# A change to a kernel

A Trainium2 kernel in raw Bass. Each change is traced through the code before it is run; then its result is given, and at the end why.

## The inputs

From the reference program:

~~~python
kernel_name = 'mk_macaron_d1_jaxref_r8_198225'
_drawn_inputs = setup_inputs
def setup_inputs(seed: int=0):
    np.random.seed(seed)
    _w = jnp.asarray
    def _L0_attn_setup():
        import jax, jax.numpy as jnp
        import numpy as np
        EMBED = 128
        HEADS = 16
        HEAD_DIM = EMBED // HEADS
        key = jax.random.key(seed)
        k1, k2, k3, k4, k5 = jax.random.split(key, 5)
        scale = 1.0 / np.sqrt(EMBED)
        return {'x': jax.random.normal(k1, (4, 256, EMBED), dtype=jnp.float32), 'qkv_w': jax.random.uniform(k2, (3 * EMBED, EMBED), minval=-scale, maxval=scale, dtype=jnp.float32), 'qkv_b': jax.random.uniform(k3, (3 * EMBED,), minval=-scale, maxval=scale, dtype=jnp.float32), 'out_w': jax.random.uniform(k4, (EMBED, EMBED), minval=-scale, maxval=scale, dtype=jnp.float32), 'out_b': jax.random.uniform(k5, (EMBED,), minval=-scale, maxval=scale, dtype=jnp.float32)}
    _L0_attn_in = _L0_attn_setup()
    def _L0_ffn_setup():
        import jax, jax.numpy as jnp
        import numpy as np
        DIM = 128
        HIDDEN = 384
        SCALE = 1.0 / 127.0
        def _dequant(w_int, dtype):
            return w_int.astype(dtype) * jnp.asarray(SCALE, dtype)
        key = jax.random.key(seed)
        k_x, k_g, k_u, k_d = jax.random.split(key, 4)
        x = jax.random.normal(k_x, (4, 256, DIM), dtype=jnp.float32)
        w_gate = jax.random.randint(k_g, (HIDDEN, DIM), -127, 128, dtype=jnp.int32)
        w_up = jax.random.randint(k_u, (HIDDEN, DIM), -127, 128, dtype=jnp.int32)
        w_down = jax.random.randint(k_d, (DIM, HIDDEN), -127, 128, dtype=jnp.int32)
        return {'x': x, 'w_gate': w_gate, 'w_up': w_up, 'w_down': w_down}
    _L0_ffn_in = _L0_ffn_setup()
    _d = {'L0_attn_x': _L0_attn_in['x'], 'L0_attn_qkv_w': _L0_attn_in['qkv_w'], 'L0_attn_qkv_b': _L0_attn_in['qkv_b'], 'L0_attn_out_w': _L0_attn_in['out_w'], 'L0_attn_out_b': _L0_attn_in['out_b'], 'L0_ffn_w_gate': _L0_ffn_in['w_gate'], 'L0_ffn_w_up': _L0_ffn_in['w_up'], 'L0_ffn_w_down': _L0_ffn_in['w_down']}
    _x0 = _d['L0_attn_x']
    _d['L0_attn_x'] = jax.random.normal(jax.random.fold_in(jax.random.key(seed), 1), (4, 1024, 128), dtype=_x0.dtype)
    del _x0
    return _d
def setup_inputs(seed=0):
    import zlib
    import numpy as np
    out = dict(_drawn_inputs(seed))
    spreads = {}
    factors = {'L0_attn_qkv_w': 8.0, 'L0_attn_qkv_b': 8.0, 'L0_attn_out_w': 8.0, 'L0_attn_out_b': 64.0}
    for name, (base, spread) in spreads.items():
        noise = np.random.default_rng([zlib.crc32(name.encode()), seed]).standard_normal(out[name].shape)
        drawn = base * np.exp(spread * noise) if base else spread * noise
        out[name] = jnp.asarray(drawn.astype(out[name].dtype))
    for name, factor in factors.items():
        out[name] = (out[name] * factor).astype(out[name].dtype)
    return out
~~~

## The kernel

This version passes the check below.

~~~python
from contextlib import ExitStack
import concourse.bass as bass
from concourse import mybir
ALU = mybir.AluOpType
ACT = mybir.ActivationFunctionType
AX = mybir.AxisListType
F32 = mybir.dt.float32
BF16 = mybir.dt.bfloat16
I32 = mybir.dt.int32
P = 128
BATCH, SEQ, DIM = 4, 1024, 128
HEADS = 16
DH = DIM // HEADS
HID = 384
SCALE_INT8 = 1.0 / 127.0
SCALE_QK = float(DH) ** -0.5
EPS = 1e-5
ROWS = BATCH * SEQ
TILES = ROWS // P
BLK = 512
BT = BLK // P
NBLK = ROWS // BLK
CH = HID // P
GH = 4
BG = HEADS // GH
GROUPS = BATCH * BG
UQ = 512
KT = SEQ // P
STEPS = KT
LEAD = 3
O_STEP = 2
M_STEP = 6
PARTS = 3
QK_ROWS = PARTS * PARTS * DH
ALL_ROWS = QK_ROWS + PARTS
NBUF = 2
VW = 32
LOADS = 1 + PARTS
def past(count):
    return not isinstance(count, int) or count > 0
def run_blocks(eng, step, after_first=None, before_last=None):
    step(0, 0, 0)
    if after_first:
        after_first()
    step(1, 1, 0)
    with eng.Fori(1, NBLK // 2 - 1) as i:
        step(2 * i, 0, i)
        step(2 * i + 1, 1, i)
    if before_last:
        before_last()
    step(NBLK - 2, 0, NBLK // 2 - 1)
    step(NBLK - 1, 1, NBLK // 2 - 1)
def run_groups(eng, step):
    step(0, 0, 0)
    step(1, 1, 0)
    with eng.Fori(1, GROUPS // NBUF - 1) as i:
        for k in range(NBUF):
            step(i * NBUF + k, k, i)
    step(GROUPS - 2, 0, GROUPS // NBUF - 1)
    step(GROUPS - 1, 1, GROUPS // NBUF - 1)
def macaron(nc, x_in, wqkv_t, qk_b, v_b, wo_t, out_b, wg_t, wu_t, wd_t, out):
    with ExitStack() as ctx:
        def sb(name, shape, dt):
            return ctx.enter_context(nc.sbuf_tensor(name, shape, dt))
        def psum(name, shape):
            return ctx.enter_context(nc.psum_tensor(name, shape, F32))
        def sem(name):
            return ctx.enter_context(nc.semaphore(name))
        q_scr = nc.dram_tensor("q_parts_scratch", [GROUPS, PARTS, DH, GH, SEQ], BF16).ap()
        k_scr = nc.dram_tensor("k_parts_scratch", [GROUPS, PARTS, DH, GH, SEQ], BF16).ap()
        x = sb("x", [P, TILES, DIM], F32)
        stats = sb("stats", [P, TILES, 6], F32)
        mean = sb("mean", [P, TILES], F32)
        rstd = sb("rstd", [P, TILES], F32)
        ln_a = sb("ln_a", [P, TILES], F32)
        ln_b = sb("ln_b", [P, TILES], F32)
        ln_d = sb("ln_d", [P, TILES], F32)
        ln_c = sb("ln_c", [P, TILES], F32)
        eps = sb("eps", [P, 1], F32)
        xn = sb("xn", [P, 2, BT, DIM], F32)
        xT = sb("xT", [P, 2, BLK], F32)
        wi = sb("wi", [P, 3, HID], I32)
        w_gate = sb("w_gate", [P, HID], F32)
        w_up = sb("w_up", [P, HID], F32)
        w_down = sb("w_down", [P, CH, DIM], F32)
        w_qkv = sb("w_qkv", [P, 3 * DIM], F32)
        w_out = sb("w_out", [P, DIM], F32)
        b_qk = sb("b_qk", [P, 2], F32)
        b_v = sb("b_v", [P, 1], F32)
        b_out = sb("b_out", [P, DIM], F32)
        ident = sb("ident", [P, P], F32)
        ident_b = sb("ident_b", [P, P], BF16)
        silu = sb("silu", [P, CH, BLK], F32)
        hid = sb("hid", [P, 2, CH, BLK], F32)
        parts = sb("parts", [P, BATCH, 2, PARTS, SEQ], BF16)
        resid = sb("resid", [P, 2, 2, BLK], F32)
        v_all = sb("v_all", [P, GROUPS, KT, GH * DH], F32)
        v_stage = sb("v_stage", [P, NBUF, KT, GH, VW], F32)
        q_stack = sb("q_stack", [P, NBUF, GH, SEQ], BF16)
        k_stack = sb("k_stack", [P, NBUF, GH, SEQ], BF16)
        probs = sb("probs", [P, 2, GH, UQ], F32)
        nmax = sb("nmax", [P, 2, GH, BT], F32)
        zero = sb("zero", [P, 1], F32)
        m_res = sb("m_res", [P, GH, BT], F32)
        m_parts = sb("m_parts", [P, 2, GH, PARTS, BT], BF16)
        m_rows = sb("m_rows", [2 * PARTS * BT, 2, 2, P], BF16)
        o_sb = sb("o_sb", [P, UQ], F32)
        o_inv = sb("o_inv", [P, BT, GH], F32)
        att = (parts[:, 0:2].rearrange("p b t i r -> p (b t i r)").bitcast(F32)[:, 0:ROWS]
               .rearrange("p (g k e) -> p g k e", g=GROUPS, k=KT))
        att_stage = sb("att_stage", [P, 2, BT, DIM], F32)
        attT = sb("attT", [P, 2, BLK], F32)
        def block_part(b, par, t, i):
            return parts[:, bass.ds(b, 1), t, i, par * BLK:(par + 1) * BLK].rearrange("p o r -> p (o r)")
        ps_a = [psum(f"ps_a{h}", [P, 2, 512]) for h in range(2)]
        ps_b = [psum(f"ps_b{h}", [P, 512]) for h in range(2)]
        ps_o = psum("ps_o", [P, 512])
        ps_m = psum("ps_m", [P, 512])
        gate_bank = [ps_a[0][:, 0, :], ps_a[1][:, 0, :], ps_b[0][:, :]]
        up_bank = [ps_a[0][:, 1, :], ps_a[1][:, 1, :], ps_b[1][:, :]]
        q_bank = [ps_a[0][:, 0, :], ps_a[0][:, 1, :]]
        k_bank = [ps_a[1][:, 0, :], ps_a[1][:, 1, :]]
        v_bank = [ps_b[0][:, :], ps_b[1][:, :]]
        m_psum = ps_m[:, :].bitcast(BF16)[0:2 * PARTS * BT, 0:2 * P]
        o_psum = ps_m[:, :].rearrange("p (q h c) -> p q h c", q=BT, h=GH)
        x_loaded = [sem(f"x_loaded{i}") for i in range(2)]
        ffn_w_loaded = sem("ffn_w_loaded")
        attn_w_loaded = sem("attn_w_loaded")
        consts_set = sem("consts_set")
        zeroed = sem("zeroed")
        weights_ready = sem("weights_ready")
        stats_done = sem("stats_done")
        ln_chain = sem("ln_chain")
        var_ready = sem("var_ready")
        std_ready = sem("std_ready")
        xn_ready = sem("xn_ready")
        xT_done = sem("xT_done")
        xT_copied = sem("xT_copied")
        gate_done = sem("gate_done")
        up_done = sem("up_done")
        silu_done = sem("silu_done")
        hid_done = sem("hid_done")
        down_done = sem("down_done")
        res_done = sem("res_done")
        q_done = sem("q_done")
        k_done = sem("k_done")
        v_done = sem("v_done")
        v_copied = sem("v_copied")
        hi_done = sem("hi_done")
        resid_done = sem("resid_done")
        q_mid_done = sem("q_mid_done")
        k_mid_done = sem("k_mid_done")
        q_low_done = sem("q_low_done")
        k_low_done = sem("k_low_done")
        stored = sem("stored")
        qk_loaded = [sem(f"qk_loaded{i}") for i in range(NBUF)]
        v_staged = sem("v_staged")
        a_ready = sem("a_ready")
        max_done = sem("max_done")
        split_chain = sem("split_chain")
        m_split = sem("m_split")
        m_transposed = sem("m_transposed")
        m_rows_ready = sem("m_rows_ready")
        m_loaded = [sem(f"m_loaded{i}") for i in range(2)]
        s_ready = sem("s_ready")
        exp_done = sem("exp_done")
        pv_done = sem("pv_done")
        o_copied = sem("o_copied")
        o_transposed = sem("o_transposed")
        inv_done = sem("inv_done")
        rows_written = sem("rows_written")
        bias_added = sem("bias_added")
        staged = sem("staged")
        attT_done = sem("attT_done")
        attT_copied = sem("attT_copied")
        proj_done = sem("proj_done")
        proj_added = sem("proj_added")
        out_stored = sem("out_stored")
        block = ctx.enter_context(nc.Block())
        @block.sync
        def _(sp):
            x_t = x_in.rearrange("(t p) d -> p t d", p=P)
            for b in range(BATCH):
                sp.dma_start(x[:, KT * b:KT * (b + 1), :],
                             x_t[:, KT * b:KT * (b + 1), :]).then_inc(x_loaded[min(b, 1)], 16)
            def store(b):
                for t, scr, ready in ((0, q_scr, q_low_done), (1, k_scr, k_low_done)):
                    sp.wait_ge(ready, 2 * b + 2)
                    for i in range(PARTS):
                        dst = scr[bass.ds(BG * b, BG), i].rearrange("g d h t -> g (d h) t")
                        sp.dma_start(dst, parts[:, bass.ds(b, 1), t, i, :].rearrange("p o r -> p (o r)"))\
                            .then_inc(stored, 16)
            def load_stacks(g, c):
                k_parts = k_scr[bass.ds(g, 1)].rearrange("o i d h t -> o (i d) (h t)")
                sp.dma_start(k_stack[0:QK_ROWS, c, :, :],
                             k_parts.broadcast_to((PARTS, PARTS * DH, GH * SEQ))).then_inc(qk_loaded[c], 16)
                for i in range(PARTS):
                    lo = i * PARTS * DH
                    q_part = q_scr[bass.ds(g, 1), i].rearrange("o d h t -> o d (h t)")
                    sp.dma_start(q_stack[lo:lo + PARTS * DH, c, :, :],
                                 q_part.broadcast_to((PARTS, DH, GH * SEQ))).then_inc(qk_loaded[c], 16)
            store(0)
            sp.wait_ge(stored, 16 * 2 * PARTS)
            sp.wait_ge(zeroed, 1)
            load_stacks(0, 0)
            with sp.Fori(1, BATCH) as b:
                store(b)
            sp.wait_ge(stored, 16 * 2 * PARTS * BATCH)
            load_stacks(1, 1)
            def load_max(v, half, c):
                sp.wait_ge(m_rows_ready, v + 1)
                for h in range(GH):
                    dst = q_stack[QK_ROWS:ALL_ROWS, c, h, half * UQ:(half + 1) * UQ]
                    lo = h % 2 * PARTS * BT
                    sp.dma_start(dst.rearrange("i (t q) -> i t q", t=BT),
                                 m_rows[lo:lo + PARTS * BT, half, h // 2, :]).then_inc(m_loaded[half], 16)
            load_max(0, 0, 0)
            def group(g, c, i):
                load_max(2 * g + 1, 1, c)
                if not (isinstance(g, int) and g == GROUPS - 1):
                    load_max(2 * g + 2, 0, 1 - c)
                if not (isinstance(g, int) and g + NBUF >= GROUPS):
                    sp.wait_ge(s_ready, GH * STEPS * 2 * (g + 1))
                    load_stacks(g + NBUF, c)
            run_groups(sp, group)
            out_t = out.rearrange("(t p) d -> p t d", p=P)
            def write(n, par, b):
                sp.wait_ge(res_done, NBLK + n + 1)
                sp.dma_start(out_t[:, bass.ds(BT * n, BT), :],
                             x[:, bass.ds(BT * n, BT), :]).then_inc(out_stored, 16)
            run_blocks(sp, write)
            sp.wait_ge(out_stored, 16 * NBLK)
        @block.gpsimd
        def _(pool):
            pool.memset(ident[:], 0.0).then_inc(split_chain, 1)
            pool.memset(ident_b[:], 0.0).then_inc(split_chain, 1)
            pool.wait_ge(split_chain, 2)
            pool.affine_select(out=ident[:], in_=ident[:], compare_op=ALU.not_equal, fill=1.0, base=0,
                               pattern=[[-1, P]], channel_multiplier=1)
            pool.affine_select(out=ident_b[:], in_=ident_b[:], compare_op=ALU.not_equal, fill=1.0, base=0,
                               pattern=[[-1, P]], channel_multiplier=1).then_inc(consts_set, 1)
            pool.memset(v_stage[:], 0.0).then_inc(split_chain, 1)
            pool.wait_ge(split_chain, 3)
            pool.memset(v_stage[:, :, :, :, DH:DH + 1], 1.0)
            pool.memset(q_stack[:], 0.0)
            pool.memset(zero[:, :], 0.0)
            pool.memset(k_stack[:], 1.0).then_inc(zeroed, 1)
            def split_block(n, par, b):
                pool.wait_ge(resid_done, 2 * n + 2)
                pool.tensor_tensor(block_part(b, par, 1, 1), resid[:, par, 1, :],
                                   zero[:, :].broadcast_to((P, BLK)), ALU.add).then_inc(k_mid_done, 1)
                pool.wait_ge(k_mid_done, n + 1)
                pool.tensor_tensor(block_part(b, par, 1, 2), resid[:, par, 1, :], block_part(b, par, 1, 1),
                                   ALU.subtract).then_inc(k_low_done, 1)
            pool.wait_ge(zeroed, 1)
            run_blocks(pool, split_block)
            def stage_v(g, c):
                if past(g - NBUF + 1):
                    pool.wait_ge(pv_done, 2 * STEPS * (g - NBUF + 1))
                pool.tensor_tensor(v_stage[:, c, :, :, 0:DH],
                                   v_all[:, bass.ds(g, 1), :, :].rearrange("p o k (h d) -> p (o k) h d", h=GH),
                                   zero[:, :].unsqueeze(2).unsqueeze(3).broadcast_to((P, KT, GH, DH)),
                                   ALU.add).then_inc(v_staged, 1)
            def split_max(v, half):
                m, hi, mid, low = (nmax[:, half], m_parts[:, half, :, 0, :], m_parts[:, half, :, 1, :],
                                   m_parts[:, half, :, 2, :])
                pool.wait_ge(max_done, GH * BT * (v + 1))
                if past(v - 1):
                    pool.wait_ge(m_transposed, v - 1)
                z = zero[:, :].unsqueeze(2).broadcast_to((P, GH, BT))
                pool.tensor_tensor(hi, m, z, ALU.add).then_inc(split_chain, 1)
                pool.wait_ge(split_chain, 3 * v + 4)
                pool.tensor_tensor(m_res[:], m, hi, ALU.subtract).then_inc(split_chain, 1)
                pool.wait_ge(split_chain, 3 * v + 5)
                pool.tensor_tensor(mid, m_res[:], z, ALU.add).then_inc(split_chain, 1)
                pool.wait_ge(split_chain, 3 * v + 6)
                pool.tensor_tensor(low, m_res[:], mid, ALU.subtract).then_inc(m_split, 1)
            pool.wait_ge(v_copied, NBLK)
            stage_v(0, 0)
            split_max(0, 0)
            def group(g, c, i):
                last = isinstance(g, int) and g == GROUPS - 1
                if not last:
                    stage_v(g + 1, 1 - c)
                split_max(2 * g + 1, 1)
                if not last:
                    split_max(2 * g + 2, 0)
            pool.wait_ge(xn_ready, 2 * NBLK)
            pool.wait_ge(attn_w_loaded, 16 * 5)
            pool.tensor_tensor(x[:], x[:], b_out[:, :].unsqueeze(1).broadcast_to((P, TILES, DIM)),
                               ALU.add).then_inc(bias_added, 1)
            run_groups(pool, group)
        @block.scalar
        def _(act):
            act.dma_start(wi[:, 0, :], wg_t).then_inc(ffn_w_loaded, 16)
            act.dma_start(wi[:, 1, :], wu_t).then_inc(ffn_w_loaded, 16)
            act.dma_start(wi[:, 2, :].rearrange("p (c d) -> p c d", c=CH),
                          wd_t.rearrange("(c p) d -> p c d", p=P)).then_inc(ffn_w_loaded, 16)
            def load_attention_weights():
                act.dma_start(w_qkv[:, :], wqkv_t).then_inc(attn_w_loaded, 16)
                act.dma_start(w_out[:, :], wo_t).then_inc(attn_w_loaded, 16)
                act.dma_start(b_qk[:, :], qk_b).then_inc(attn_w_loaded, 16)
                act.dma_start(b_v[:, :], v_b.rearrange("(p o) -> p o", o=1)).then_inc(attn_w_loaded, 16)
                act.dma_start(b_out[:, :], out_b.rearrange("(o d) -> o d", o=1)
                              .broadcast_to((P, DIM))).then_inc(attn_w_loaded, 16)
            def std(k, lo, hi):
                act.wait_ge(var_ready, k + 1)
                act.activation(rstd[:, lo:hi], ln_a[:, lo:hi], ACT.Sqrt, bias=eps[:, 0:1]).then_inc(std_ready, 1)
            def copy_xT(L, par):
                act.wait_ge(xT_done, L + 1)
                act.copy(xT[:, par, :], ps_m[:, :]).then_inc(xT_copied, 1)
            def ffn(f0, l0, after_first=None):
                def step(n, par, b):
                    f = f0 + n
                    for c in range(CH):
                        if c == CH - 1 and not (isinstance(n, int) and n == NBLK - 1):
                            copy_xT(l0 + n + 1, 1 - par)
                        act.wait_ge(gate_done, CH * f + c + 1)
                        if past(CH * f + c + 1 - CH):
                            act.wait_ge(hid_done, CH * f + c + 1 - CH)
                        act.activation(silu[:, c, :], gate_bank[c], ACT.Silu).then_inc(silu_done, 1)
                run_blocks(act, step, after_first)
            std(0, 0, KT)
            copy_xT(0, 0)
            load_attention_weights()
            ffn(0, 0, lambda: std(1, KT, TILES))
            std(2, 0, TILES - BT)
            copy_xT(NBLK, 0)
            std(3, TILES - BT, TILES)
            def qkv_step(n, par, b):
                for t, bank, done in ((0, q_bank[par], q_done), (1, k_bank[par], k_done)):
                    act.wait_ge(done, n + 1)
                    act.activation(block_part(b, par, t, 0), bank, ACT.Identity,
                                   bias=b_qk[:, t:t + 1]).then_inc(hi_done, 1)
                if not (isinstance(n, int) and n == NBLK - 1):
                    copy_xT(NBLK + n + 1, 1 - par)
                v_dst = v_all[:, bass.ds(BG * b, BG), par * BT:(par + 1) * BT, :].rearrange("p g t e -> p t g e")
                act.wait_ge(v_done, n + 1)
                act.copy(v_dst, v_bank[par].rearrange("p (t g e) -> p t g e", t=BT, g=BG)).then_inc(v_copied, 1)
            act.wait_ge(attn_w_loaded, 16 * 5)
            run_blocks(act, qkv_step)
            def unit(u, half):
                for s in range(STEPS):
                    g = STEPS * u + s
                    if s == 1 and past(u):
                        copy_o(u - 1)
                    for h in range(GH):
                        act.wait_ge(s_ready, GH * g + h + 1)
                        if h == 0 and past(g - 1):
                            act.wait_ge(pv_done, g - 1)
                        act.activation(probs[:, s % 2, h, :], ps_b[h % 2][:, :], ACT.Exp,
                                       scale=SCALE_QK).then_inc(exp_done, 1)
            def copy_o(u):
                act.wait_ge(pv_done, STEPS * (u + 1))
                if past(u):
                    act.wait_ge(o_transposed, u)
                act.copy(o_sb[:, :], ps_o[:, :]).then_inc(o_copied, 1)
            for half in range(2):
                unit(half, half)
            with act.Fori(1, GROUPS) as g:
                for half in range(2):
                    unit(2 * g + half, half)
            copy_o(2 * GROUPS - 1)
            def stage(n, par, b):
                if past(n - 1):
                    act.wait_ge(attT_done, n - 1)
                act.copy(att_stage[:, par, :, :].rearrange("p t (g e) -> p t g e", g=BG),
                         att[:, bass.ds(BG * b, BG), par * BT:(par + 1) * BT, :]
                         .rearrange("p g t e -> p t g e")).then_inc(staged, 1)
            def proj_step(n, par, b):
                if not (isinstance(n, int) and n == NBLK - 1):
                    stage(n + 1, 1 - par, b + par)
                act.wait_ge(attT_done, n + 1)
                if past(n - 1):
                    act.wait_ge(proj_done, n - 1)
                act.activation(attT[:, par, :], ps_b[par][:, :], ACT.Identity,
                               bias=b_v[:, 0:1]).then_inc(attT_copied, 1)
            act.wait_ge(rows_written, 2 * GROUPS)
            stage(0, 0, 0)
            run_blocks(act, proj_step)
            std(4, 0, TILES - 2 * BT)
            copy_xT(2 * NBLK, 0)
            std(5, TILES - 2 * BT, TILES)
            ffn(NBLK, 2 * NBLK)
        @block.vector
        def _(dve):
            dve.memset(eps[:, :], EPS).then_inc(consts_set, 1)
            chain = [0]
            def link(ins):
                chain[0] += 1
                ins.then_inc(ln_chain, 1)
                dve.wait_ge(ln_chain, chain[0])
            def variance(lo, hi):
                t = slice(lo, hi)
                mean_e, ss_e, mean_o, ss_o = stats[:, t, 1], stats[:, t, 2], stats[:, t, 4], stats[:, t, 5]
                dve.tensor_tensor(ln_c[:, t], ss_e, ss_o, ALU.add)
                dve.tensor_tensor(ln_d[:, t], mean_e, mean_o, ALU.add)
                link(dve.tensor_tensor(ln_a[:, t], mean_e, mean_o, ALU.subtract))
                dve.tensor_scalar(mean[:, t], ln_d[:, t], 0.5, None, ALU.mult)
                link(dve.scalar_tensor_tensor(ln_b[:, t], ln_a[:, t], 0.25, ln_a[:, t], ALU.mult, ALU.mult))
                dve.scalar_tensor_tensor(ln_a[:, t], ln_c[:, t], 1.0 / DIM, ln_b[:, t], ALU.mult,
                                         ALU.add).then_inc(var_ready, 1)
            def inverse(k, lo, hi):
                dve.wait_ge(std_ready, k + 1)
                link(dve.reciprocal(rstd[:, lo:hi], rstd[:, lo:hi]))
            def norm(n, L, par):
                if past(L - 1):
                    dve.wait_ge(xT_done, L - 1)
                for j in range(BT):
                    t = BT * n + j
                    ins = dve.tensor_scalar(xn[:, par, j, :],
                                            x[:, bass.ds(t, 1), :].rearrange("p o d -> p (o d)"),
                                            mean[:, bass.ds(t, 1)], rstd[:, bass.ds(t, 1)],
                                            ALU.subtract, ALU.mult)
                ins.then_inc(xn_ready, 1)
            def block_stats(n):
                for j in range(BT):
                    t = BT * n + j
                    ins = dve.bn_stats(stats[:, bass.ds(t, 1), :].rearrange("p o s -> p (o s)"),
                                       x[:, bass.ds(t, 1), :].rearrange("p o d -> p (o d)"))
                return ins
            def ffn(f0, l0, with_stats):
                def residual(n):
                    f = f0 + n
                    rows = x[:, bass.ds(BT * n, BT), :].rearrange("p t d -> p (t d)")
                    dve.wait_ge(down_done, f + 1)
                    dve.scalar_tensor_tensor(rows, ps_o[:, :], 0.5, rows, ALU.mult, ALU.add).then_inc(res_done, 1)
                    if with_stats:
                        dve.wait_ge(res_done, f + 1)
                        block_stats(n).then_inc(stats_done, 1)
                def step(n, par, b):
                    f = f0 + n
                    for c in range(CH):
                        dve.wait_ge(silu_done, CH * f + c + 1)
                        dve.wait_ge(up_done, CH * f + c + 1)
                        dve.tensor_tensor(hid[:, par, c, :], up_bank[c], silu[:, c, :],
                                          ALU.mult).then_inc(hid_done, 1)
                        if c == 0 and past(n):
                            residual(n - 1)
                    if f0 == 0 and isinstance(n, int) and n == 0:
                        inverse(1, KT, TILES)
                    if not (isinstance(n, int) and n >= NBLK - 2):
                        norm(n + 2, l0 + n + 2, par)
                return step, residual
            def x_stats(first, blocks):
                for n in blocks:
                    ins = block_stats(n)
                link(ins)
            dve.wait_ge(x_loaded[0], 16)
            x_stats(0, range(2))
            variance(0, KT)
            dve.wait_ge(ffn_w_loaded, 16 * 3)
            dve.tensor_scalar(w_gate[:, :], wi[:, 0, :], SCALE_INT8, None, ALU.mult)
            dve.tensor_scalar(w_up[:, :], wi[:, 1, :], SCALE_INT8, None, ALU.mult)
            dve.tensor_scalar(w_down[:, :, :].rearrange("p c d -> p (c d)"), wi[:, 2, :], SCALE_INT8, None,
                              ALU.mult).then_inc(weights_ready, 1)
            inverse(0, 0, KT)
            norm(0, 0, 0)
            norm(1, 1, 1)
            dve.wait_ge(x_loaded[1], 16 * (BATCH - 1))
            x_stats(1, range(2, NBLK))
            variance(KT, TILES)
            step, residual = ffn(0, 0, True)
            run_blocks(dve, step)
            dve.wait_ge(stats_done, NBLK - 1)
            variance(0, TILES - BT)
            inverse(2, 0, TILES - BT)
            norm(0, NBLK, 0)
            residual(NBLK - 1)
            dve.wait_ge(stats_done, NBLK)
            variance(TILES - BT, TILES)
            inverse(3, TILES - BT, TILES)
            norm(1, NBLK + 1, 1)
            def qkv_step(n, par, b):
                for t, bank in ((0, q_bank[par]), (1, k_bank[par])):
                    dve.wait_ge(hi_done, 2 * n + t + 1)
                    if t == 1 and past(n - 1):
                        dve.wait_ge(k_low_done, n - 1)
                    dve.scalar_tensor_tensor(resid[:, par, t, :], bank, b_qk[:, t:t + 1],
                                             block_part(b, par, t, 0), ALU.add,
                                             ALU.subtract).then_inc(resid_done, 1)
                dve.wait_ge(resid_done, 2 * n + 1)
                dve.tensor_copy(block_part(b, par, 0, 1), resid[:, par, 0, :]).then_inc(q_mid_done, 1)
                if not (isinstance(n, int) and n >= NBLK - 2):
                    norm(n + 2, NBLK + n + 2, par)
                dve.wait_ge(q_mid_done, n + 1)
                dve.tensor_tensor(block_part(b, par, 0, 2), resid[:, par, 0, :], block_part(b, par, 0, 1),
                                  ALU.subtract).then_inc(q_low_done, 1)
            dve.wait_ge(attn_w_loaded, 16 * 5)
            run_blocks(dve, qkv_step)
            def maxima(v, half, s):
                if s == 0 and past(v - 1):
                    dve.wait_ge(m_split, v - 1)
                for j in range(2):
                    h, t = 2 * (s % 2) + j, s // 2
                    dve.wait_ge(a_ready, 2 * (STEPS * v + s) + j + 1)
                    dve.tensor_reduce(nmax[:, half, h, t:t + 1], ps_a[j][:, :, :], AX.XY, ALU.max,
                                      negate=True).then_inc(max_done, 1)
            def read_max(v, v_group, v_half):
                dve.wait_ge(m_transposed, v + 1)
                if past(v_group):
                    dve.wait_ge(m_loaded[v_half], 16 * GH * v_group)
                dve.tensor_copy(m_rows[:, v_half, :, :].rearrange("p h q -> p (h q)"), m_psum).then_inc(m_rows_ready, 1)
            def write_rows(w, w_group, w_half):
                dve.wait_ge(o_transposed, w + 1)
                dve.reciprocal(o_inv[:, :, :], o_psum[:, :, :, DH]).then_inc(inv_done, 1)
                dve.wait_ge(inv_done, w + 1)
                dst = att[:, bass.ds(w_group, 1), w_half * BT:(w_half + 1) * BT, :]
                dve.tensor_tensor(dst.rearrange("p o q (h e) -> p (o q) h e", h=GH), o_psum[:, :, :, 0:DH],
                                  o_inv[:, :, :].unsqueeze(3).broadcast_to((P, BT, GH, DH)),
                                  ALU.mult).then_inc(rows_written, 1)
            for s in range(STEPS):
                maxima(0, 0, s)
            for s in range(LEAD):
                maxima(1, 1, s)
            read_max(0, 0, 0)
            def group(g):
                last = isinstance(g, int) and g == GROUPS - 1
                for half in range(2):
                    u = 2 * g + half
                    for s in range(STEPS):
                        if s + LEAD < STEPS:
                            if not (last and half == 1):
                                maxima(u + 1, 1 - half, s + LEAD)
                        elif not last:
                            maxima(u + 2, half, s + LEAD - STEPS)
                        if s == O_STEP and not (isinstance(g, int) and u == 0):
                            write_rows(u - 1, g + half - 1, 1 - half)
                        if s == M_STEP and not (last and half == 1):
                            read_max(u + 1, g + half, 1 - half)
            group(0)
            with dve.Fori(1, GROUPS - 1) as g:
                group(g)
            group(GROUPS - 1)
            write_rows(2 * GROUPS - 1, GROUPS - 1, 1)
            def proj_step(n, par, b):
                rows = x[:, bass.ds(BT * n, BT), :].rearrange("p t d -> p (t d)")
                dve.wait_ge(proj_done, n + 1)
                dve.tensor_tensor(rows, ps_a[par][:, 0, :], rows, ALU.add).then_inc(proj_added, 1)
                dve.wait_ge(proj_added, n + 1)
                block_stats(n).then_inc(stats_done, 1)
            def first_variance():
                dve.wait_ge(stats_done, 2 * NBLK - 2)
                variance(0, TILES - 2 * BT)
            dve.wait_ge(bias_added, 1)
            run_blocks(dve, proj_step, before_last=first_variance)
            inverse(4, 0, TILES - 2 * BT)
            norm(0, 2 * NBLK, 0)
            norm(1, 2 * NBLK + 1, 1)
            dve.wait_ge(stats_done, 2 * NBLK)
            variance(TILES - 2 * BT, TILES)
            inverse(5, TILES - 2 * BT, TILES)
            step, residual = ffn(NBLK, 2 * NBLK, False)
            run_blocks(dve, step)
            residual(NBLK - 1)
        @block.tensor
        def _(pe):
            def transpose_xn(L, par):
                pe.wait_ge(xn_ready, L + 1)
                if past(L):
                    pe.wait_ge(xT_copied, L)
                for j in range(BT):
                    mm = pe.transpose(ps_m[:, j * P:(j + 1) * P], xn[:, par, j, :], ident[:, :])
                mm.then_inc(xT_done, 1)
            def ffn(f0, l0):
                def hidden(n, par, c):
                    f = f0 + n
                    free = CH * f + c + 1 - CH
                    if c == 0:
                        pe.wait_ge(xT_copied, l0 + n + 1)
                    if past(free):
                        pe.wait_ge(silu_done, free)
                    pe.matmul(gate_bank[c], w_gate[:, c * P:(c + 1) * P], xT[:, par, :],
                              start=True, stop=True).then_inc(gate_done, 1)
                    if past(free):
                        pe.wait_ge(hid_done, free)
                    pe.matmul(up_bank[c], w_up[:, c * P:(c + 1) * P], xT[:, par, :],
                              start=True, stop=True).then_inc(up_done, 1)
                def down(n, par):
                    f = f0 + n
                    pe.wait_ge(hid_done, CH * (f + 1))
                    if past(f):
                        pe.wait_ge(res_done, f)
                    for j in range(BT):
                        for c in range(CH):
                            mm = pe.matmul(ps_o[:, j * P:(j + 1) * P], hid[:, par, c, j * P:(j + 1) * P],
                                           w_down[:, c, :], start=(c == 0), stop=(c == CH - 1))
                    mm.then_inc(down_done, 1)
                def step(n, par, b):
                    hidden(n, par, 0)
                    if past(n):
                        down(n - 1, 1 - par)
                    hidden(n, par, 1)
                    if not (isinstance(n, int) and n == NBLK - 1):
                        transpose_xn(l0 + n + 1, 1 - par)
                    hidden(n, par, 2)
                run_blocks(pe, step)
                down(NBLK - 1, 1)
            pe.wait_ge(consts_set, 2)
            transpose_xn(0, 0)
            pe.wait_ge(weights_ready, 1)
            ffn(0, 0)
            transpose_xn(NBLK, 0)
            def qkv_step(n, par, b):
                pe.wait_ge(xT_copied, NBLK + n + 1)
                if past(n - 1):
                    pe.wait_ge(resid_done, 2 * (n - 1))
                pe.matmul(q_bank[par], w_qkv[:, 0:DIM], xT[:, par, :], start=True, stop=True).then_inc(q_done, 1)
                pe.matmul(k_bank[par], w_qkv[:, DIM:2 * DIM], xT[:, par, :],
                          start=True, stop=True).then_inc(k_done, 1)
                if not (isinstance(n, int) and n == NBLK - 1):
                    transpose_xn(NBLK + n + 1, 1 - par)
                if past(n - 1):
                    pe.wait_ge(v_copied, n - 1)
                for j in range(BT):
                    mm = pe.matmul(v_bank[par][:, j * P:(j + 1) * P], xT[:, par, j * P:(j + 1) * P],
                                   w_qkv[:, 2 * DIM:3 * DIM], start=True, stop=True)
                mm.then_inc(v_done, 1)
            pe.wait_ge(attn_w_loaded, 16 * 5)
            run_blocks(pe, qkv_step)
            def scores_a(v, c, half, s, j, kh):
                h, q0 = 2 * (s % 2) + j, half * UQ + s // 2 * P
                index = 2 * (STEPS * v + s) + j
                if kh == 0 and past(index - 1):
                    pe.wait_ge(max_done, index - 1)
                mm = pe.matmul(ps_a[j][:, kh, :], q_stack[0:QK_ROWS, c, h, q0:q0 + P],
                               k_stack[0:QK_ROWS, c, h, kh * 512:(kh + 1) * 512], start=True, stop=True)
                if kh == 1:
                    mm.then_inc(a_ready, 1)
            def scores_b(u, c, half, s, h):
                index = GH * (STEPS * u + s) + h
                if past(index - 1):
                    pe.wait_ge(exp_done, index - 1)
                pe.matmul(ps_b[h % 2][:, :], k_stack[0:ALL_ROWS, c, h, s * P:(s + 1) * P],
                          q_stack[0:ALL_ROWS, c, h, half * UQ:(half + 1) * UQ],
                          start=True, stop=True).then_inc(s_ready, 1)
            def pv(u, g, c, s):
                pe.wait_ge(exp_done, GH * (STEPS * u + s + 1))
                if s == 0:
                    pe.wait_ge(v_staged, g + 1)
                    if past(u):
                        pe.wait_ge(o_copied, u)
                for h in range(GH):
                    mm = pe.matmul(ps_o[VW * h:VW * (h + 1), :], v_stage[:, c, s, h, :], probs[:, s % 2, h, :],
                                   start=(s == 0), stop=(s == STEPS - 1))
                mm.then_inc(pv_done, 1)
            def transpose_o(w):
                pe.wait_ge(o_copied, w + 1)
                if isinstance(w, int) and w == 2 * GROUPS - 1:
                    pe.wait_ge(rows_written, w)
                else:
                    pe.wait_ge(m_rows_ready, w + 2)
                for t in range(BT):
                    mm = pe.transpose(ps_m[:, t * P:(t + 1) * P], o_sb[:, t * P:(t + 1) * P], ident[:, :])
                mm.then_inc(o_transposed, 1)
            def transpose_max(v, v_half):
                pe.wait_ge(m_split, v + 1)
                if past(v - 1):
                    pe.wait_ge(rows_written, v - 1)
                for j in range(2):
                    mm = pe.transpose(m_psum[:, j * P:(j + 1) * P],
                                      m_parts[:, v_half, 2 * j:2 * j + 2].rearrange("p h i t -> p (h i t)"),
                                      ident_b[:, :])
                mm.then_inc(m_transposed, 1)
            pe.wait_ge(resid_done, 2 * NBLK)
            pe.wait_ge(qk_loaded[0], 16 * LOADS)
            for n in range(STEPS + LEAD):
                for j in range(2):
                    for kh in range(2):
                        scores_a(n // STEPS, 0, n // STEPS, n % STEPS, j, kh)
            transpose_max(0, 0)
            pe.wait_ge(v_copied, NBLK)
            def group(g, c, turn):
                last = isinstance(g, int) and g == GROUPS - 1
                for half in range(2):
                    u = 2 * g + half
                    for s in range(STEPS):
                        n = s + LEAD
                        if n < STEPS:
                            v, v_c, v_half, exists = u + 1, (c + half) % NBUF, 1 - half, not (last and half == 1)
                        else:
                            v, v_c, v_half, exists = u + 2, 1 - c, half, not last
                        if n == STEPS and half == 0 and not last:
                            pe.wait_ge(qk_loaded[1 - c], 16 * LOADS * (turn + (1 if c == 0 else 2)))
                        if s == 0:
                            pe.wait_ge(m_loaded[half], 16 * GH * (g + 1))
                        def rows_max(j, kh):
                            if exists:
                                scores_a(v, v_c, v_half, n % STEPS, j, kh)
                        scores_b(u, c, half, s, 0)
                        rows_max(0, 0)
                        scores_b(u, c, half, s, 1)
                        rows_max(0, 1)
                        rows_max(1, 0)
                        scores_b(u, c, half, s, 2)
                        rows_max(1, 1)
                        scores_b(u, c, half, s, 3)
                        if s > 0:
                            pv(u, g, c, s - 1)
                        elif half == 1:
                            pv(u - 1, g, c, STEPS - 1)
                        elif not (isinstance(g, int) and g == 0):
                            pv(u - 1, g - 1, 1 - c, STEPS - 1)
                        if s == O_STEP and not (isinstance(g, int) and u == 0):
                            transpose_o(u - 1)
                        if s == M_STEP and not (last and half == 1):
                            transpose_max(u + 1, 1 - half)
            run_groups(pe, group)
            pv(2 * GROUPS - 1, GROUPS - 1, 1, STEPS - 1)
            transpose_o(2 * GROUPS - 1)
            def transpose_att(n, par):
                pe.wait_ge(staged, n + 1)
                if past(n - 1):
                    pe.wait_ge(attT_copied, n - 1)
                for j in range(BT):
                    mm = pe.transpose(ps_b[par][:, j * P:(j + 1) * P], att_stage[:, par, j, :], ident[:, :])
                mm.then_inc(attT_done, 1)
            def proj_step(n, par, b):
                if not (isinstance(n, int) and n == NBLK - 1):
                    transpose_att(n + 1, 1 - par)
                pe.wait_ge(attT_copied, n + 1)
                if past(n - 1):
                    pe.wait_ge(proj_added, n - 1)
                for j in range(BT):
                    mm = pe.matmul(ps_a[par][:, 0, j * P:(j + 1) * P], attT[:, par, j * P:(j + 1) * P], w_out[:, :],
                                   start=True, stop=True)
                mm.then_inc(proj_done, 1)
            pe.wait_ge(rows_written, 2 * GROUPS)
            transpose_att(0, 0)
            run_blocks(pe, proj_step)
            transpose_xn(2 * NBLK, 0)
            pe.wait_ge(proj_added, NBLK)
            ffn(NBLK, 2 * NBLK)
def kernel(L0_attn_x, L0_attn_qkv_w, L0_attn_qkv_b, L0_attn_out_w, L0_attn_out_b, L0_ffn_w_gate, L0_ffn_w_up,
           L0_ffn_w_down):
    import numpy as np
    import concourse.bacc as bacc
    from concourse.bass_utils import run_bass_kernel_spmd as run
    w_qk = np.asarray(L0_attn_qkv_w)[:2 * DIM].reshape(2, BG, GH, DH, DIM).transpose(0, 1, 3, 2, 4)
    w_all = np.concatenate([w_qk.reshape(2 * DIM, DIM), np.asarray(L0_attn_qkv_w)[2 * DIM:]])
    b_qk = np.asarray(L0_attn_qkv_b)[:2 * DIM].reshape(2, BG, GH, DH).transpose(0, 1, 3, 2)
    arrays = {
        "x_in": np.ascontiguousarray(L0_attn_x).reshape(ROWS, DIM),
        "wqkv_t": np.ascontiguousarray(w_all.T),
        "qk_b": np.ascontiguousarray(b_qk.reshape(2, DIM).T),
        "v_b": np.ascontiguousarray(np.asarray(L0_attn_qkv_b)[2 * DIM:]),
        "wo_t": np.ascontiguousarray(np.asarray(L0_attn_out_w).T),
        "out_b": np.ascontiguousarray(L0_attn_out_b),
        "wg_t": np.ascontiguousarray(np.asarray(L0_ffn_w_gate).T),
        "wu_t": np.ascontiguousarray(np.asarray(L0_ffn_w_up).T),
        "wd_t": np.ascontiguousarray(np.asarray(L0_ffn_w_down).T),
    }
    nc = bacc.Bacc("TRN2", target_bir_lowering=False, num_devices=1)
    args = [nc.dram_tensor(name, a.shape, mybir.dt.from_np(a.dtype), kind="ExternalInput").ap()
            for name, a in arrays.items()]
    out = nc.dram_tensor("out", (ROWS, DIM), F32, kind="ExternalOutput").ap()
    macaron(nc, *args, out)
    r = run(nc, [arrays], core_ids=[0])
    return r.results[0]["out"].reshape(BATCH, SEQ, DIM)
~~~

## The check

Each version is built for the chip and then run in the instruction-level simulator with its race detector on. The run must end, and the outputs must be finite and agree with the reference within bounds. A version can fail by a data race, a semaphore race, a deadlock, NaN or inf, wrong values, a read of memory that it has not written, or a refusal by the build. The simulator fills memory that was never written with NaN and refuses most reads of bytes that still belong to an earlier tile. The race detector takes semaphore waits and drains, with what follows from them, as order. Queue order serves between TensorE's matmuls and transposes, except in the row-tile case below; on another engine it does not order a compute instruction's write after an earlier compute instruction's read, whatever the distance. It also counts as data races, when nothing orders them, two engines on one PSUM bank and 32-partition quadrant, reads included; two matmuls from different row tiles of one tiling mode into one bank and quadrant; and two Pool instructions in which different Q7 cores both read or both write the same 16 partitions, the cores being counted from each operand's start partition. A wait on an engine's compute instruction covers its earlier compute instructions. Most reads of SBUF or PSUM bytes last written under another tensor's name are refused, padding included.

## Change 1, to the kernel above

~~~diff
--- before.py
+++ after.py
@@ -29,10 +29,11 @@
 STEPS = KT
 LEAD = 3
 O_STEP = 2
-M_STEP = 6
+M_STEP = 5
 PARTS = 3
 QK_ROWS = PARTS * PARTS * DH
 ALL_ROWS = QK_ROWS + PARTS
+THIRD_BANK = [s for s in range(STEPS) if s not in (O_STEP + 1, M_STEP, M_STEP + 1)]
 NBUF = 2
 VW = 32
 LOADS = 1 + PARTS
@@ -121,6 +122,8 @@
         q_bank = [ps_a[0][:, 0, :], ps_a[0][:, 1, :]]
         k_bank = [ps_a[1][:, 0, :], ps_a[1][:, 1, :]]
         v_bank = [ps_b[0][:, :], ps_b[1][:, :]]
+        def b_bank(s, h):
+            return ps_m if h == GH - 1 and s in THIRD_BANK else ps_b[h % 2]
         m_psum = ps_m[:, :].bitcast(BF16)[0:2 * PARTS * BT, 0:2 * P]
         o_psum = ps_m[:, :].rearrange("p (q h c) -> p q h c", q=BT, h=GH)
         x_loaded = [sem(f"x_loaded{i}") for i in range(2)]
@@ -342,25 +345,17 @@
             def unit(u, half):
                 for s in range(STEPS):
                     g = STEPS * u + s
-                    if s == 1 and past(u):
-                        copy_o(u - 1)
                     for h in range(GH):
                         act.wait_ge(s_ready, GH * g + h + 1)
                         if h == 0 and past(g - 1):
                             act.wait_ge(pv_done, g - 1)
-                        act.activation(probs[:, s % 2, h, :], ps_b[h % 2][:, :], ACT.Exp,
+                        act.activation(probs[:, s % 2, h, :], b_bank(s, h)[:, :], ACT.Exp,
                                        scale=SCALE_QK).then_inc(exp_done, 1)
-            def copy_o(u):
-                act.wait_ge(pv_done, STEPS * (u + 1))
-                if past(u):
-                    act.wait_ge(o_transposed, u)
-                act.copy(o_sb[:, :], ps_o[:, :]).then_inc(o_copied, 1)
             for half in range(2):
                 unit(half, half)
             with act.Fori(1, GROUPS) as g:
                 for half in range(2):
                     unit(2 * g + half, half)
-            copy_o(2 * GROUPS - 1)
             def stage(n, par, b):
                 if past(n - 1):
                     act.wait_ge(attT_done, n - 1)
@@ -501,6 +496,11 @@
                 if past(v_group):
                     dve.wait_ge(m_loaded[v_half], 16 * GH * v_group)
                 dve.tensor_copy(m_rows[:, v_half, :, :].rearrange("p h q -> p (h q)"), m_psum).then_inc(m_rows_ready, 1)
+            def copy_o(u):
+                dve.wait_ge(pv_done, STEPS * (u + 1))
+                if past(u):
+                    dve.wait_ge(o_transposed, u)
+                dve.tensor_copy(o_sb[:, :], ps_o[:, :]).then_inc(o_copied, 1)
             def write_rows(w, w_group, w_half):
                 dve.wait_ge(o_transposed, w + 1)
                 dve.reciprocal(o_inv[:, :, :], o_psum[:, :, :, DH]).then_inc(inv_done, 1)
@@ -519,6 +519,8 @@
                 for half in range(2):
                     u = 2 * g + half
                     for s in range(STEPS):
+                        if s == 1 and not (isinstance(g, int) and u == 0):
+                            copy_o(u - 1)
                         if s + LEAD < STEPS:
                             if not (last and half == 1):
                                 maxima(u + 1, 1 - half, s + LEAD)
@@ -532,6 +534,7 @@
             with dve.Fori(1, GROUPS - 1) as g:
                 group(g)
             group(GROUPS - 1)
+            copy_o(2 * GROUPS - 1)
             write_rows(2 * GROUPS - 1, GROUPS - 1, 1)
             def proj_step(n, par, b):
                 rows = x[:, bass.ds(BT * n, BT), :].rearrange("p t d -> p (t d)")
@@ -629,9 +632,16 @@
                     mm.then_inc(a_ready, 1)
             def scores_b(u, c, half, s, h):
                 index = GH * (STEPS * u + s) + h
-                if past(index - 1):
+                third = h == GH - 1 and s in THIRD_BANK
+                if third and past(index - 3):
+                    pe.wait_ge(exp_done, index - 3)
+                elif not third and past(index - 1):
                     pe.wait_ge(exp_done, index - 1)
-                pe.matmul(ps_b[h % 2][:, :], k_stack[0:ALL_ROWS, c, h, s * P:(s + 1) * P],
+                if third and s == O_STEP + 2 and past(u):
+                    pe.wait_ge(rows_written, u)
+                if third and s == (M_STEP + 2) % STEPS:
+                    pe.wait_ge(m_rows_ready, u + 2 if M_STEP + 2 < STEPS else u + 1)
+                pe.matmul(b_bank(s, h)[:, :], k_stack[0:ALL_ROWS, c, h, s * P:(s + 1) * P],
                           q_stack[0:ALL_ROWS, c, h, half * UQ:(half + 1) * UQ],
                           start=True, stop=True).then_inc(s_ready, 1)
             def pv(u, g, c, s):
@@ -646,6 +656,8 @@
                 mm.then_inc(pv_done, 1)
             def transpose_o(w):
                 pe.wait_ge(o_copied, w + 1)
+                if not (isinstance(w, int) and w == 2 * GROUPS - 1):
+                    pe.wait_ge(exp_done, GH * (STEPS * (w + 1) + O_STEP + 1))
                 if isinstance(w, int) and w == 2 * GROUPS - 1:
                     pe.wait_ge(rows_written, w)
                 else:
@@ -655,6 +667,8 @@
                 mm.then_inc(o_transposed, 1)
             def transpose_max(v, v_half):
                 pe.wait_ge(m_split, v + 1)
+                if past(v):
+                    pe.wait_ge(exp_done, GH * (STEPS * (v - 1) + M_STEP) + (GH if M_STEP in THIRD_BANK else 0))
                 if past(v - 1):
                     pe.wait_ge(rows_written, v - 1)
                 for j in range(2):
@@ -694,6 +708,8 @@
                         rows_max(1, 0)
                         scores_b(u, c, half, s, 2)
                         rows_max(1, 1)
+                        if s == M_STEP and not (last and half == 1):
+                            transpose_max(u + 1, 1 - half)
                         scores_b(u, c, half, s, 3)
                         if s > 0:
                             pv(u, g, c, s - 1)
@@ -703,8 +719,6 @@
                             pv(u - 1, g - 1, 1 - c, STEPS - 1)
                         if s == O_STEP and not (isinstance(g, int) and u == 0):
                             transpose_o(u - 1)
-                        if s == M_STEP and not (last and half == 1):
-                            transpose_max(u + 1, 1 - half)
             run_groups(pe, group)
             pv(2 * GROUPS - 1, GROUPS - 1, 1, STEPS - 1)
             transpose_o(2 * GROUPS - 1)
~~~

### Trace

1. Hunks in order.
 - `M_STEP` goes from 6 to 5. `THIRD_BANK` drops steps 3, 5 and 6, which leaves [0, 1, 2, 4, 7].
 - `b_bank` sends head 3 of those steps to `ps_m`; all other heads stay on `ps_b[h % 2]`.
 - ScalarE: `copy_o` and its waits on `pv_done` and `o_transposed` leave; Exp reads `b_bank(s, h)`.
 - VectorE: `copy_o` arrives at `s == 1`, ahead of `maxima`, and once after the last group. It touches `ps_o`, `o_sb` and `o_copied`.
 - TensorE `scores_b`: the `exp_done` wait becomes `index - 3` for the third bank, with new waits on `rows_written` (step 4) and `m_rows_ready` (step 7).
 - `transpose_o` and `transpose_max` gain `exp_done` waits.
 - `transpose_max` moves ahead of `scores_b(u, c, half, s, 3)` and runs at s=5.

2. Sizes. GROUPS = 4*4 = 16, so units u run 0..31 and STEPS is 8. `ps_m` is [P, 512] fp32, one bank, the same shape as `ps_b`. No memory is added. `dve.tensor_copy(o_sb[:, :], ps_o[:, :])` has one fp32 PSUM source and an SBUF destination, which VectorE may do.

3. Does head 3 overwrite scores in `ps_m` that Exp has not read? The wait is `pe.wait_ge(exp_done, index - 3)` with index = 4(8u+s)+3, so the value is 4(8u+s): every Exp through step s-1. At u=1, s=1 it is 36, which covers all of step 0, including its head 3 in `ps_m`. For `ps_b[1]`, head 1 of step s+1 waits for index-1, which covers head 1 of step s, its last user or an older one. Closed by these counts.

4. First use of `ps_m` for scores: u=0, s=0, h=3, where `past(index - 3)` is past(0) and false. Could VectorE still be reading `m_psum` in `read_max(0, 0, 0)`? At s=0 TensorE has executed `pe.wait_ge(m_loaded[half], 16 * GH * (g + 1))`, value 64. Those DMAs were issued after `sp.wait_ge(m_rows_ready, v + 1)`, so the read has finished. Closed.

5. `transpose_o(u-1)` at s=2 follows head 3 of step 2 in `ps_m`. Its new wait with w=u-1 is 4(8u+3). For u=1 that is 44, all Exps of unit 1 through step 2. `m_rows_ready >= u+1` is met by `read_max(u)` in the preceding unit. Step 3 leaves `ps_m` alone. At step 4, `pe.wait_ge(rows_written, u)` stands before head 3; `write_rows(u-1)` raises that semaphore to u, and its wait covers the earlier reciprocal read too. No two engines meet on the bank there.

6. `transpose_max(u+1)` at s=5 waits with v=u+1 for 4(8u+5)+0, since 5 is not in the list: for u=0 that is 20, every Exp through step 4, whose head 3 was the last in `ps_m`. It also waits for `rows_written >= u` when u>=1. Steps 5 and 6 use `ps_b` for head 3. Closed as to data.

7. Can the earlier M_STEP starve `m_split`? `split_max(u+1)` needs `max_done >= 16(u+2)`, the maxima of step 7 of unit u+1. With LEAD 3, TensorE issues those scores at s=4 and VectorE reduces them at its own s=4. Pool also runs `stage_v(g + 1)`, which waits for `pv_done >= 16g`, reached at u=2g, s=0. So `m_split` reaches u+2 without anything from s=5. VectorE at s=5 first runs `maxima(u + 2, ..., 0)`, whose `scores_a` come before the moved transpose in the same step. No cycle.

8. `copy_o` on VectorE at unit u, s=1 waits for `pv_done >= 8u`. The last one comes from `pv(u-1, ..., 7)` at TensorE s=0. TensorE's `scores_a` at s=0 (n=3) need only maxima of step 2, and at s=1 (n=4) those of step 3, which VectorE did at s=0 before the copy. `pv(u, ..., 0)` at s=1 waits for `o_copied >= u`; the copy can run before it. The `o_sb` overwrite waits for `o_transposed >= u-1`, so `transpose_o(u-2)` has read it. `ps_o` is not restarted before the copy. Both directions close.

9. The step-7 wait: `if third and s == (M_STEP + 2) % STEPS`, that is s == 7, and `pe.wait_ge(m_rows_ready, u + 2 if M_STEP + 2 < STEPS else u + 1)`. Since 7 < 8 the value is u+2.
 - u=0: wait for 2. `read_max(0)` gave 1 and VectorE's `read_max(1)` at s=5 gives 2. It passes.
 - u=15: wait for 17, given by `read_max(16)` at s=5 of the same unit. It passes.
 - u=30: wait for 32, given by `read_max(31)` in group 15, half 0. It passes.
 - u=31: wait for 33. Who supplies the 33rd increment?

10. Count of `m_rows_ready`. Its only increment is in `read_max`, one each. There is one call before the groups, then one per unit under `if s == M_STEP and not (last and half == 1)`: units 0..30, so 31. The total is 32. `transpose_max` has the same guard, so no 33rd transposition exists either. `scores_b` has no such guard: it is called for all steps of all units with h=3, and the literal g=15 gives u=31 in the unrolled last group. Step 7 is in `THIRD_BANK`, so the wait is emitted with the value 33.

11. Is a later producer possible? TensorE stops at unit 31, s=7, before the head-3 matmul. `s_ready` stays at 4*255+3 = 1023, while ScalarE's last Exp waits for 1024. VectorE passes its last maxima, then at `copy_o(2 * GROUPS - 1)` waits for `pv_done >= 256`. `pv` for step 6 of unit 31 comes after the stuck matmul in that step, so `pv_done` stops at 254. SP waits on `res_done` in `write`; Pool has finished its groups. No queue holds another `read_max`, so nobody can release TensorE.

12. Weighing. The new traffic on `ps_m` is ordered at every hand-over checked: between Exp and both transposes, and between VectorE reads and the next scores. No race or illegal operand appears ahead of the last unit. The certain fault, on every schedule, is the wait for `m_rows_ready >= 33` at unit 31, step 7, against 32 increments. The forecast is a deadlock.

Verdict before the run: it deadlocks (chance of passing: 2 in 100).

### Result

The version deadlocked.

~~~text
DeadlockException: Deadlock detected!
simulate(): machine quiescent with 40 timeline(s) still parked — deadlock:
  core 0 I-1339: parked on SemWait { wait: SyncWait { sync_type: semaphore, id: 142, ant_name: Some("s_ready"), wait_mode: sem_ge_reg, wait_value: None, wait_reg: Some("Activation_tmp_1336") }, receive_overhead_ns: 8 }
  core 0 I-2679: parked on SemWait { wait: SyncWait { sync_type: semaphore, id: 144, ant_name: Some("pv_done"), wait_mode: sem_ge_imm, wait_value: Some(256), wait_reg: None }, receive_overhead_ns: 11 }
  core 0 I-280: parked on SemWait { wait: SyncWait { sync_type: semaphore, id: 119, ant_name: Some("res_done"), wait_mode: sem_ge_imm, wait_value: Some(9), wait_reg: None }, receive_overhead_ns: 0 }
  core 0 I-5996: parked on SemWait { wait: SyncWait { sync_type: semaphore, id: 139, ant_name: Some("m_rows_ready"), wait_mode: sem_ge_imm, wait_value: Some(33), wait_reg: None }, receive_overhead_ns: 29 }
[cut]
~~~

## Trying a fix

Steps 9 to 11 hold. The message's `m_rows_ready` wait for 33 is TensorE's at unit 31, step 7; `s_ready`, `pv_done` at 256 and `res_done` at 9 follow from it. Unit 31 has no `transpose_max`, so a repair can drop that wait there alone.

~~~diff
--- before.py
+++ after.py
@@ -640,5 +640,5 @@
                 if third and s == O_STEP + 2 and past(u):
                     pe.wait_ge(rows_written, u)
-                if third and s == (M_STEP + 2) % STEPS:
+                if third and s == (M_STEP + 2) % STEPS and not (isinstance(u, int) and u == 2 * GROUPS - 1):
                     pe.wait_ge(m_rows_ready, u + 2 if M_STEP + 2 < STEPS else u + 1)
                 pe.matmul(b_bank(s, h)[:, :], k_stack[0:ALL_ROWS, c, h, s * P:(s + 1) * P],
~~~

Unit 31 is a literal in the unrolled last group, so only its wait goes. Its step-7 matmul still waits for `exp_done` at 1020, past the step-4 scores in `ps_m`; the step-4 wait for `rows_written` at 31 covers the last VectorE read. Units 0 to 30 need at most 32 increments, which exist. The risk is a fault hidden behind the deadlock, in the last hand-over or the numbers; the recount finds none. Chance of passing: 92 in 100.

The patched version passed the check.

The run confirms that dropping the one wait lets the program end with right outputs; the patched version was not run on a chip. The patch cures the fault: head 3 of step 7 in unit 31 keeps `ps_m`, and no overlap is given up. With `M_STEP` 6 the guard would drop the wrapped `u + 1` wait at step 0 of unit 31, whose count of 32 is reached; the `m_loaded` wait at that step would still cover that read. No other place needs mending now.

## Why change 1 failed

The rule is that a wait for at least a count can pass only if the program raises the semaphore that far; it comes from the code's own increments against its last wait value. Before the change `scores_b` never used `ps_m` and had no such wait, and `transpose_o` turned to `rows_written` for its last unit. A chip would hang too (not run): the Trainium skill's page on debugging hangs lists unsatisfiable semaphore waits as a cause.

The trace in hindsight. Steps 9 and 10 decided it, and step 11 predicted which queues the message shows parked. The result settles the last-unit wait. The patched version's pass agrees with steps 3 to 6 on the `ps_m` hand-overs, and with steps 7 and 8 on the moved transpose and copy, in the simulator; it settles nothing about the chip.

To carry over. When a change adds a semaphore wait in a loop whose producer is skipped in the last trip, compare the last wait value with the total number of increments. Where the value is larger, give the wait the producer's guard, if nothing else needs it there, or wait for a count that is reached.
